# A change to a kernel

A Trainium2 kernel in Tile. Each change is traced through the code before it is run; then its result is given, and at the end why.

## The inputs

From the reference program:

~~~python
kernel_name = 'mk_conv_seq_d4_conv_nhwc192_0ccca6'
~~~

The reference program's inputs, by name, type and shape:

~~~text
x: float32 [8, 56, 56, 192]
L0_conv_bn1_g: float32 [96]
L0_conv_bn1_b: float32 [96]
L0_conv_bn1_m: float32 [96]
L0_conv_bn1_v: float32 [96]
L0_conv_bn2_g: float32 [96]
L0_conv_bn2_b: float32 [96]
L0_conv_bn2_m: float32 [96]
L0_conv_bn2_v: float32 [96]
L0_conv_bn3_g: float32 [96]
L0_conv_bn3_b: float32 [96]
L0_conv_bn3_m: float32 [96]
L0_conv_bn3_v: float32 [96]
L0_conv_conv1_w: float32 [3, 3, 96, 96]
L0_conv_conv1_b: float32 [96]
L0_conv_conv2_w: float32 [3, 3, 96, 96]
L0_conv_conv2_b: float32 [96]
L0_conv_conv3_w: float32 [1, 1, 96, 96]
L0_conv_conv3_b: float32 [96]
L0_conv_ln_g: float32 [96]
L0_conv_ln_b: float32 [96]
L0_conv_in_proj_w: float32 [384, 96]
L0_conv_conv2d_w: float32 [3, 3, 1, 192]
L0_conv_conv2d_b: float32 [192]
L0_conv_x_proj_w: float32 [4, 38, 192]
L0_conv_dt_proj_w: float32 [4, 192, 6]
L0_conv_dt_proj_b: float32 [4, 192]
L0_conv_A_logs: float32 [4, 192, 16]
L0_conv_Ds: float32 [4, 192]
L0_conv_out_norm_g: float32 [192]
L0_conv_out_norm_b: float32 [192]
L0_conv_out_proj_w: float32 [96, 192]
L1_conv_x_proj_weight: float32 [4, 44, 192]
L1_conv_dt_projs_weight: float32 [4, 192, 12]
L1_conv_dt_projs_bias: float32 [4, 192]
L1_conv_A_logs: float32 [768, 16]
L1_conv_Ds: float32 [768]
L1_conv_ln_weight: float32 [192]
L1_conv_ln_bias: float32 [192]
L2_conv_x_proj_weight: float32 [4, 44, 192]
L2_conv_dt_projs_weight: float32 [4, 192, 12]
L2_conv_dt_projs_bias: float32 [4, 192]
L2_conv_A_logs: float32 [768, 16]
L2_conv_Ds: float32 [768]
L2_conv_ln_weight: float32 [192]
L2_conv_ln_bias: float32 [192]
L3_conv_qkv_w: float32 [576, 192]
L3_conv_qkv_b: float32 [576]
L3_conv_proj_w: float32 [192, 192]
L3_conv_proj_b: float32 [192]
L3_conv_logit_scale: float32 [6, 1, 1]
L3_conv_cpb_w1: float32 [512, 2]
L3_conv_cpb_b1: float32 [512]
L3_conv_cpb_w2: float32 [6, 512]
L3_conv_norm1_w: float32 [192]
L3_conv_norm1_b: float32 [192]
L3_conv_norm2_w: float32 [192]
L3_conv_norm2_b: float32 [192]
L3_conv_fc1_w: float32 [768, 192]
L3_conv_fc1_b: float32 [768]
L3_conv_fc2_w: float32 [192, 768]
L3_conv_fc2_b: float32 [192]
~~~

## The kernel

This version passes the check below. Parts that the changes do not touch are left out, as marked.

~~~python
import math
from collections import deque
from contextlib import ExitStack
import numpy as np
import concourse.bass as bass
import concourse.tile as tile
from concourse import mybir
from concourse._compat import with_exitstack
from concourse.masks import make_identity
F32 = mybir.dt.float32
AF = mybir.ActivationFunctionType
ALU = mybir.AluOpType
AX = mybir.AxisListType
HW = 56
L = HW * HW
C = 192
CH = 96
T = 448
ROWS = T // HW
NR = L // T
TP = 112
N = 16
K = 4
CK = 784
NC = L // CK
HC = CK // 2
CW = CK // HW
G = 32
SN = 4
NSG = N // SN
NG = C // G * NSG
RANK = (6, 12, 12)
WS = 7
SS = 3
NW = HW // WS
WT = WS * WS
BT = NW * WT
HEADS = 6
HD = 32
FF = 768
EPS = 1e-5
LN_EXP = "natural_log_exp_and_others"
VECS = [(f"bn{i}_{s}", 1) for s in "gbmv" for i in (1, 2, 3)]
# ... lines 44 to 48 left out
VAT = {}
NV = 0
# ... lines 51 to 53 left out
class Unit:
    def __init__(self, g, k, i, n, o):
        self.g, self.k, self.i = g, k, i
        self.b, self.l = divmod(g, 3)
        self.first, self.last = n == 0, n == NC - 1
        self.begins, self.ends = o == 0, o == K - 1
        self.sums, self.next = {}, None
class Meter:
    def __init__(self, engine, load, at, fixed, slope):
        self.engine, self.load, self.at = engine, load, at
        self.fixed, self.slope = fixed, slope
    def __getattr__(self, name):
        call = getattr(self.engine, name)
        if name == "dma_start":
            return call
        def counted(out, *args, **k):
            n = 1
            for d in out.shape[1:]:
                n *= d
            self.load[self.at] += self.fixed + self.slope * n
            return call(out, *args, **k)
        return counted
class Engines:
    def __init__(self, nc):
        self.load = {"PE": 0.0, "ACT": 0.0, "DVE": 0.0, "POOL": 0.0}
        self.tensor = Meter(nc.tensor, self.load, "PE", 0.05, 0.0020)
        self.scalar = Meter(nc.scalar, self.load, "ACT", 0.07, 0.00108)
        self.vector = Meter(nc.vector, self.load, "DVE", 0.15, 0.00103)
        self.gpsimd = Meter(nc.gpsimd, self.load, "POOL", 0.18, 0.00213)
        self.sync = nc.sync
class Task:
    def __init__(self, work):
        self.work, self.at = work, 0
    def go(self, now):
        wait = next(self.work, None)
        if wait is None:
            return False
        self.at = now + wait
        return True
class Net:
    def __init__(self, ctx, tc, a, out):
        self.tc, self.nc, self.a, self.out = tc, tc.nc, a, out
        self.cp = ctx.enter_context(tc.tile_pool(name="const", bufs=1))
        self.dram = ctx.enter_context(tc.tile_pool(name="dram", bufs=1, space=bass.MemoryType.DRAM))
        self.dram2 = ctx.enter_context(
            tc.tile_pool(name="dram2", bufs=2, space=bass.MemoryType.DRAM)
        )
        ps = ctx.enter_context(tc.tile_pool(name="psp", bufs=1, space=bass.MemoryType.PSUM))
        self.banks = deque(ps.tile([128, 512], F32, name=f"ps_p{n}") for n in range(2))
        self.scans = ctx.enter_context(ExitStack())
        big = self.scans.enter_context(tc.tile_pool(name="big", bufs=1))
        acts = [big.tile([128, 2, L], F32, name=f"act{n}") for n in range(2)]
        self.bufs = [t[:CH] for t in acts]
        self.dtw = acts[0][CH:, 0, : 3 * K * C].rearrange("p (l k c) -> p l k c", l=3, k=K)
        self.ranks = acts[1][CH:, 0, :CK]
        self.constants(ctx)
        self.wout = self.const("wout", [CH, 2, C])
        ctx = self.scans
        self.psum = ctx.enter_context(tc.tile_pool(name="psum", bufs=2, space=bass.MemoryType.PSUM))
        self.psum1 = ctx.enter_context(tc.tile_pool(name="psum1", bufs=1, space=bass.MemoryType.PSUM))
        for n in (1, 2, 4):
            setattr(self, f"s{n}", ctx.enter_context(tc.tile_pool(name=f"s{n}", bufs=n)))
        self.s6 = ctx.enter_context(tc.tile_pool(name="s6", bufs=HCS))
        self.aux = [self.s1.tile([CH, 2, HC], F32, name=f"aux{n}") for n in range(2)]
        self.nc.gpsimd.memset(self.ranks[:1], 1.0)
        self.wprd = self.dram.tile([CH, 2, C], F32, name="wprd")
        self.wf2d = self.dram.tile([128, FF // 128, C], F32, name="wf2d")
        self.biasd = self.dram.tile([WT, 4, HEADS, WT], F32, name="biasd")
        self.done = set()
        self.nc = Engines(tc.nc)
        self.load = self.nc.load
        self.now, self.rank, self.asked, self.forced = 0, 0, [-9] * 3, False
        self.ahead, self.urgent, self.back = deque(), deque(), deque()
        self.u0, self.sz, self.xl, self.u3, self.bcd = {}, {}, {}, {}, {}
    def ps(self, tag, p=128, n=512):
        if tag == "y":
            t = self.psum1.tile([128, 1024], F32, name="ps_y")
        elif tag == "p":
            t = self.banks[0]
            self.banks.rotate()
        else:
            t = self.psum.tile([128, 1024], F32, name=f"ps_{tag}", tag=tag)
        return t[:p, :n]
    def v(self, name, c=0):
        return self.vt[:, VAT[name] + c : VAT[name] + c + 1]
    def const(self, name, shape, src=None):
        t = self.cp.tile(shape, F32, name=name)
        self.nc.sync.dma_start(out=t, in_=self.a[src or name])
        return t
    def constants(self, ctx):
        nc, cp = self.nc, self.cp
        self.vt = self.const("vec", [CH, NV])
        self.ident = cp.tile([128, 128], F32, name="ident")
        make_identity(nc, self.ident)
        self.ones = cp.tile([CH, CH], F32, name="ones")
        nc.vector.memset(self.ones, 1.0)
        self.eps = cp.tile([128, 1], F32, name="eps")
        nc.vector.memset(self.eps, EPS)
        self.blk = self.const("blk", [CH, CH])
        self.esum = cp.tile([128, G], F32, name="esum")
# ... lines 154 to 157 left out
        for l in range(3):
            R = RANK[l]
            wx = cp.tile([CH, 2, 2, 4 * N + 2 * R], F32, name=f"wx{l}")
# ... lines 161 to 175 left out
        with self.tc.tile_pool(name="setup", bufs=1) as sp:
            rstd = sp.tile([CH, 3], F32, name="rstd")
# ... lines 178 to 180 left out
            self.bns = cp.tile([CH, 3], F32, name="bns")
            self.bnb = cp.tile([CH, 3], F32, name="bnb")
            at = VAT["bn1_g"]
            nc.vector.tensor_mul(self.bns, self.vt[:, at : at + 3], rstd)
            t = sp.tile([CH, 3], F32, name="bnt")
# ... lines 186 to 192 left out
            self.dsum = dsum = cp.tile([CH, 3, 2], F32, name="dsum")
            self.A = []
            for l in range(3):
# ... lines 196 to 198 left out
                A = cp.tile([128, K, C // G, NSG], F32, name=f"A{l}")
# ... lines 200 to 207 left out
                A = A.rearrange("p k j s -> p (k j s)")
# ... lines 209 to 211 left out
            ls = sp.tile([CH, 2], F32, name="ls")
# ... lines 213 to 215 left out
            self.scm = cp.tile([CH, 2, 3], F32, name="scm")
# ... lines 217 to 221 left out
            self.ln1024 = cp.tile([CH, 1], F32, name="ln1024")
            nc.vector.memset(self.ln1024, 10.0 * math.log(2.0))
    def l3_constants(self):
        nc = self.nc
        NT = 169
        with self.tc.tile_pool(name="setup", bufs=1) as sp:
            mean = sp.tile([128, FF // 128], F32, name="wmean")
# ... lines 229 to 255 left out
            hid = sp.tile([128, 4, NT], F32, name="chid")
            scl = sp.tile([128, NT], F32, name="cscl")
# ... lines 258 to 273 left out
            bt = sp.tile([HEADS, NT], F32, name="btab")
# ... lines 275 to 280 left out
            btd = self.dram.tile([HEADS, 13, 13], F32, name="btd")
            nc.sync.dma_start(out=btd, in_=bt.rearrange("h (i j) -> h i j", i=13))
            bias = sp.tile([WT, 4, HEADS, WT], F32, name="bias")
# ... lines 284 to 302 left out
    def bank(self, spare=0):
        (p,) = yield from self.all_banks(1, spare)
        return p
    def all_banks(self, n, spare=0):
        rank = self.rank
        while len(self.banks) < n + spare or any(at >= self.now - 1 for at in self.asked[rank + 1 :]):
            self.asked[rank] = self.now
            yield 1
        self.asked[rank] = -9
        return [self.banks.popleft() for _ in range(n)]
    def free(self, p):
        self.banks.append(p)
    def use_ln_exp(self):
        self.tc.nc.scalar.preload_act_table_set(LN_EXP)
        self.load["ACT"] += 1.3
    def table_time(self):
        while self.step % 4 not in (1, 2) and not self.forced:
            yield 1
    def other_table(self, func, *tiles):
        yield from self.table_time()
        for t in tiles:
            self.nc.scalar.activation(t, t, func)
        self.use_ln_exp()
        self.load["ACT"] += 1.3
    def together(self, width, works):
        works = deque(works)
        tasks = []
        while works or tasks:
            while works and len(tasks) < width:
                tasks.append(Task(works.popleft()))
                tasks[-1].at = self.now
            for t in tasks:
                if t.at <= self.now:
                    tasks.remove(t)
                    if t.go(self.now):
                        tasks.append(t)
                    yield 0
                    break
            else:
                yield 1
    def affine(self, dst, src, w, b):
        self.nc.scalar.activation(dst, src, AF.Identity, bias=b, scale=w)
    def ln_cm(self, x, n, sq):
        nc = self.nc
        held = yield from self.bank()
        p = held[:CH, :n]
        for c in range(2):
            nc.tensor.matmul(p, self.ones, x[:, c, :], start=c == 0, stop=c == 1)
        yield LAG
        for c in range(2):
            nc.vector.scalar_tensor_tensor(x[:, c, :], p, -1.0 / C, x[:, c, :], ALU.mult, ALU.add)
        self.free(held)
        yield 1
        yield from self.to_norm(x, n, sq)
# ... lines 357 to 360 left out
        held = yield from self.bank()
# ... lines 362 to 372 left out
    def new_image(self, b):
        self.u0[b] = self.dram2.tile([CH, 2, L], F32, name="u0d")
        self.sz[b] = self.dram2.tile([CH, 2, L], F32, name="szd")
        self.xl[b] = self.dram2.tile([CH, 2, L], F32, name="xld")
    def tokens(self, pool, b, r, name, lo, hi):
        x = self.a["x"][b].rearrange("h w c -> (h w) c")
        t = pool.tile([TP, 4, hi - lo], F32, name=name)
        self.nc.sync.dma_start(
            out=t, in_=x[r * T : (r + 1) * T, lo:hi].rearrange("(i p) c -> p i c", p=TP)
        )
        return t
    def band(self, pads, r, write):
        write(pads[r % 3][..., 1 : 1 + ROWS, 1 : 1 + HW], slice(0, ROWS))
        if r:
            write(pads[(r - 1) % 3][..., 1 + ROWS : 2 + ROWS, 1 : 1 + HW], slice(0, 1))
        if r < NR - 1:
            write(pads[(r + 1) % 3][..., 0:1, 1 : 1 + HW], slice(ROWS - 1, ROWS))
    def bands(self, pool, name, shape):
        pads = [pool.tile([CH, *shape, ROWS + 2, HW + 2], F32, name=f"{name}{n}") for n in range(3)]
        for t in pads:
            for e in (0, HW + 1):
                self.nc.gpsimd.memset(t[..., e : e + 1], 0.0)
        self.nc.gpsimd.memset(pads[0][..., 0:1, :], 0.0)
        return pads
    def bottom(self, pads, r):
        if r == NR - 1:
            self.nc.gpsimd.memset(pads[r % 3][..., ROWS + 1 :, :], 0.0)
    def load_weights(self, pool, name, shape):
        t = pool.tile(shape, F32, name=name)
        self.nc.sync.dma_start(out=t, in_=self.a[name])
        return t
    def ssm_front(self, b):
        nc, tc = self.nc, self.tc
        u0, szd = self.u0[b], self.sz[b]
        with tc.tile_pool(name="f1", bufs=1) as f1, tc.tile_pool(name="f2", bufs=2) as f2:
            wdw = self.load_weights(f1, "wdw", [CH, 2, 9])
            win = self.load_weights(f1, "win", [CH, 2 * C])
            diag = f1.tile([CH, 2, 9, CH], F32, name="diag")
# ... lines 411 to 451 left out
            for r in range(NR + 1):
                sz = u = None
                if r < NR:
# ... lines 455 to 457 left out
                    mv = f2.tile([TP, 4, 2], F32, name="mv")
                    rs = f2.tile([TP, 4], F32, name="rs0")
                    for i in range(4):
                        st = f2.tile([TP, 6], F32, name="bnst")
# ... lines 462 to 482 left out
                    xnt = f1.tile([CH, T], F32, name="xnt")
# ... lines 484 to 487 left out
                    sz = f2.tile([CH, 2, T], F32, name="sz")
                    yield from self.together(2, [gate(xnt, r, e, sz) for e in range(4)])
                if r:
                    u = f2.tile([CH, 2, T], F32, name="uband")
# ... lines 492 to 501 left out
    def conv_front(self, b):
        nc, tc = self.nc, self.tc
        xld = self.xl[b]
        with tc.tile_pool(name="f1", bufs=1) as f1, tc.tile_pool(name="f2", bufs=2) as f2:
# ... lines 506 to 510 left out
            def conv(w, pads, r):
# ... lines 512 to 522 left out
                return p, held
            def first(r):
                tok = toks.popleft()
                if r + 1 < NR:
# ... lines 527 to 534 left out
                self.bottom(pad1, r)
                self.band(pad1, r, lambda dst, rows: self.affine(
                    dst, grid(p)[:, rows, :], self.bns[:, 0:1], self.bnb[:, 0:1]
                ))
                self.free(held)
                yield 1
            def second(r):
                p, held = yield from conv(wc1, pad1, r)
                self.bottom(pad2, r)
                self.band(pad2, r, lambda dst, rows: nc.scalar.activation(
                    dst, grid(p)[:, rows, :], AF.Relu,
                    bias=self.bnb[:, 1:2], scale=self.bns[:, 1:2],
                ))
                self.free(held)
                yield 1
            def third(r):
                p, held = yield from conv(wc2, pad2, r)
                y3 = f1.tile([CH, T], F32, name="y3")
# ... lines 553 to 557 left out
                xl = f2.tile([CH, 2, T], F32, name="xl")
                tok = self.tokens(f1, b, r, "tokx", 0, C)
                def last(c):
                    held = yield from self.bank()
                    p = held[:CH, :T]
# ... lines 563 to 577 left out
                    yield 1
                yield from self.together(2, [last(c) for c in range(2)])
                nc.sync.dma_start(out=xld[:, :, r * T : (r + 1) * T], in_=xl)
            toks = deque([self.tokens(f2, b, 0, "tokl", 0, CH)])
            yield 2
            for r in range(NR + 2):
                if r < NR:
                    yield from first(r)
                if 1 <= r <= NR:
                    yield from second(r - 1)
                if r >= 2:
                    yield from third(r - 2)
        self.done.add(("xl", b))
    def after(self, g, i):
        b, l = divmod(g, 3)
        if g >= 0:
            if l == 0:
                yield from self.wait(("sz", b), ("xl", b))
            yield from self.together(2, [self.after_half(g, 2 * i + q) for q in range(2)])
        if l == 2 or g < 0:
            if b + 1 < self.B:
                bands = range(i * CK // T, -(-(i + 1) * CK // T))
                yield from self.wait(*(("u0", b + 1, r) for r in bands))
                at = slice(i * CK, (i + 1) * CK)
                self.nc.sync.dma_start(
                    out=self.bufs[(g + 1) % 2][:, :, at], in_=self.u0[b + 1][:, :, at]
                )
            self.done.add(("u3", b, i))
        if g + 1 < 3 * self.B:
            yield from self.project(g + 1, 0, i)
    def after_half(self, g, q):
        nc = self.nc
        b, l = divmod(g, 3)
        at = slice(q * HC, (q + 1) * HC)
        y = self.bufs[(g + 1) % 2][:, :, at]
        aux = self.aux[q % 2]
        yield from self.ln_cm(y, HC, aux)
        if l == 2:
            w = aux.rearrange("p c (a b) -> p c a b", b=HW)
            for c in range(2):
                src = y[:, c, :].rearrange("p (a b) -> p a b", b=HW)
                for d, s in (
                    (slice(0, HW - SS), slice(SS, HW)), (slice(HW - SS, HW), slice(0, SS)),
                ):
                    self.affine(w[:, c, :, d], src[:, :, s], self.v("nw2", c), self.v("nb2", c))
# ... lines 623 to 630 left out
        if l == 0:
            yield 1
            for c in range(2):
                nc.gpsimd.tensor_mul(y[:, c, :], y[:, c, :], aux[:, c, :])
            yield 1
            nc.sync.dma_start(out=aux, in_=self.xl[b][:, :, at])
# ... lines 637 to 649 left out
    def project(self, g, par, i):
        nc = self.nc
        l = g % 3
        W = 4 * N + 2 * RANK[l]
        u = self.bufs[g % 2]
        if (g, par) not in self.bcd:
            self.bcd[g, par] = self.dram2.tile([W, L], F32, name=f"bcd{l}{par}")
        for q in range(2 * i, 2 * i + 2):
            held = yield from self.bank()
            p = held[:W, :HC]
            for c in range(2):
                nc.tensor.matmul(
                    p, self.wx[l][:, c, par, :], view(u, par, c, q * HC, HC),
                    start=c == 0, stop=c == 1,
                )
            yield LAG
            t = self.s2.tile([128, HC], F32, name="bcx")[:W]
            nc.scalar.copy(t, p)
            self.free(held)
            yield 1
            nc.sync.dma_start(out=self.bcd[g, par][:, q * HC : (q + 1) * HC], in_=t)
        self.done.add(("bc", g, par, i))
    def columns(self, g):
        for i in range(NC):
            yield from self.project(g, 1, i)
    def piece(self, queue, force=False):
        if not queue or (queue[0].at > self.now and not force) or queue[0].work.gi_running:
            return False
        task, rank = queue[0], self.rank
        self.forced = force
        self.rank = 2 if queue is self.ahead else int(queue is self.urgent)
        if not task.go(self.now):
            queue.remove(task)
        self.rank = rank
        return True
    def wait(self, *keys):
        while any(key not in self.done for key in keys):
            yield 1
    def need(self, *keys):
        for key in keys:
            while key not in self.done:
                queues = self.ahead, self.urgent, self.back
                assert any([self.piece(q, True) for q in queues]), key
                self.now += 1
    def run(self):
        nc = self.nc
        self.B = self.a["x"].shape[0]
        units = []
        for g in range(3 * self.B):
            for o, k in enumerate((0, 1, 3, 2) if g % 2 == 0 else (2, 1, 3, 0)):
                for n, i in enumerate(range(NC) if k < 2 else range(NC - 1, -1, -1)):
                    units.append(Unit(g, k, i, n, o))
        for n, U in enumerate(units[1:]):
            units[n].next = U
        self.ranked, self.ending = None, False
        self.use_ln_exp()
        self.new_image(0)
        self.back.append(Task(self.ssm_front(0)))
        self.back.append(Task(self.conv_front(0)))
        for i in range(NC):
            self.urgent.append(Task(self.after(-1, i)))
        self.urgent.append(Task(self.columns(0)))
        self.state = self.s1.tile([128, NG], F32, name="state")
        self.B_, self.C_, self.spread = {}, {}, {}
        steps = [
            (U, h, sg, j) for U in units for h in range(2) for sg in range(NSG) for j in range(3)
        ]
        S = len(steps)
        half = NG // 2
        self.step = 0
        self.ahead.append(Task(self.prepare(units[0], 0, 0)))
        self.need(("half", 0))
        self.ahead.append(Task(self.prepare(units[0], 1, half)))
        for sg in range(NSG):
            self.load_bc(units[0], sg)
        made, weighed, copies = {}, {}, deque()
        left = dict.fromkeys(self.load, 0.0)
        for s in range(S + 8):
            self.now += 1
            self.step = s
            for e in left:
                left[e] = min(left[e] + SPARE[e], MOST[e])
            t = s + half + 1
            if t < S and t % half == 0:
                self.ahead.append(Task(self.prepare(*steps[t][:2], t)))
            if s < S and s % half == 0:
                self.need(("half", s))
                U = steps[s][0]
                if s % (16 * NG) == 0:
                    if U.l == 0:
                        self.begin_image(U.b)
                    self.dd = self.s1.tile([CH, 2, CH], F32, name="dd")
                    for c in range(2):
                        nc.scalar.activation(
                            self.dd[:, c, :], self.ident[:CH, :CH], AF.Copy,
                            scale=self.dsum[:, U.l, c : c + 1],
                        )
            t = s - 2
            if 0 <= t < S and not steps[t][0].last:
                U, h, sg, j = steps[t]
                end = CK - 1 if U.k < 2 else 0
                nc.scalar.copy(self.at_state(h, sg, j), made[t][:, end : end + 1])
            made.pop(t, None)
            if s < S:
                made[s] = self.make(*steps[s])
            t = s - 1
            if 0 <= t < S:
                U, h, sg, j = steps[t]
                x, db = made[t]
                pool = t % 4 == 3
                hc = self.s6.tile([128, CK], F32, name="hc")
                hs = hc if pool else x
                sense = slice(None) if U.k < 2 else slice(None, None, -1)
                nc.vector.tensor_tensor_scan(
                    hs[:, sense], x[:, sense], db[:, sense],
                    0.0 if U.first else self.at_state(h, sg, j), ALU.mult, ALU.add,
                )
                if not pool:
                    nc.vector.tensor_mul(hc, hs, self.C_[U, sg])
                made[t] = hs
                weighed[t] = hc
            t = s - 2
            if 0 <= t < S and t % 4 == 3:
                U, h, sg, j = steps[t]
                nc.gpsimd.tensor_mul(weighed[t], weighed[t], self.C_[U, sg])
            t = s - 4
            if 0 <= t < S and t % 3 == 2:
                U, h, sg, j = steps[t]
                self.add_up(U, h, sg, [weighed.pop(t - 2 + d) for d in range(3)])
                if sg == NSG - 1:
                    copies.append((s + 2, U, h))
            if copies and copies[0][0] <= s:
                self.merge(*copies.popleft()[1:])
            before = dict(self.load)
            while self.piece(self.ahead):
                pass
            self.spend(left, before)
            for queue in (self.urgent, self.back):
                while min(left["PE"], left["ACT"]) > 0.0 and self.piece(queue):
                    before = self.spend(left, before)
            t = s - 4
            if 0 <= t < S and t % NG >= half and t % 3 == 2:
                n = t // NG + 1
                if n < len(units):
                    self.load_bc(units[n], t % half // 3)
        while copies:
            self.merge(*copies.popleft()[1:])
        while any([self.piece(self.urgent, True), self.piece(self.back, True)]):
            self.now += 1
        self.ending = True
        self.scans.close()
        with self.tc.tile_pool(name="pst", bufs=1, space=bass.MemoryType.PSUM) as ps:
            self.banks += [ps.tile([128, 512], F32, name=f"ps_t{n}") for n in range(6)]
            self.back.append(Task(self.attention_block(self.B - 1, ENDS)))
            while self.piece(self.back, True):
                self.now += 1
        self.in_order()
    def spend(self, left, before):
        for e in left:
            left[e] -= self.load[e] - before[e]
        return dict(self.load)
    def in_order(self):
        last = {}
        for ins in self.tc.nc.cur_bb.bb.instructions:
            if ins.engine in last:
                self.tc.add_manual_dep(
                    ins, last[ins.engine].name,
                    mybir.DependencyInfo(mybir.DependencyClass.NoSync, mybir.DependencyReason.DATA),
                    reason="order",
                )
            last[ins.engine] = ins
    def at_state(self, h, sg, j):
        n = (h * 3 + j) * NSG + sg
        return self.state[:, n : n + 1]
    def begin_image(self, b):
        self.u3[b] = self.dram2.tile([CH, 2, L], F32, name="u3d")
        if b + 1 < self.B:
            self.new_image(b + 1)
            self.back.append(Task(self.ssm_front(b + 1)))
        if b:
            self.back.append(Task(self.attention_block(b - 1)))
        if b + 1 < self.B:
            self.back.append(Task(self.conv_front(b + 1)))
        if b == 0:
            self.back.append(Task(self.l3_constants()))
    def load_bc(self, U, sg):
        rows = self.bcd[U.g, U.k % 2][:, U.i * CK : (U.i + 1) * CK]
        for j, to, name in ((0, self.B_, "bt"), (1, self.C_, "ct")):
            at = (U.k // 2) * 2 * N + j * N + sg * SN
            t = self.s4.tile([128, CK], F32, name=name)
            self.nc.sync.dma_start(
                out=t, in_=rows[at : at + SN].unsqueeze(0).to_broadcast([G, SN, CK])
            )
            to[U, sg] = t
    def prepare(self, U, h, start):
        nc = self.nc
        l, k, i = U.l, U.k, U.i
        R = RANK[l]
        if h == 0:
            self.need(("bc", U.g, k % 2, i))
            if self.load_ranks(U):
                yield 1
        delta = self.s2.tile([CH, CK], F32, name="delta")
        ps = yield from self.all_banks(2)
        for q in range(2):
            nc.tensor.matmul(
                ps[q][:CH, :HC], self.dtw[: R + 1, l, k, CH * h : CH * h + CH],
                self.ranks[: R + 1, q * HC : (q + 1) * HC], start=True, stop=True,
            )
        yield LAG
        yield from self.table_time()
        for q in range(2):
            nc.scalar.activation(
                delta[:, q * HC : (q + 1) * HC], ps[q][:CH, :HC], AF.Softplus
            )
            self.free(ps[q])
        self.use_ln_exp()
        self.load["ACT"] += 1.3
        yield 0
        if h == 1 and U.next and ("bc", U.next.g, U.next.k % 2, U.next.i) in self.done:
            self.load_ranks(U.next)
        du = self.s1.tile([CH, CK], F32, name="du")
        spread = []
        for j in range(3):
            while j and self.step < start - 4 + j:
                yield 1
            out = {}
            for t, name in ((du, "usp"), (delta, "dsp")) if j else ((delta, "dsp"), (du, "usp")):
                if t is du and j == 0:
                    yield 1
                    nc.gpsimd.tensor_mul(
                        like(du, k), like(delta, k), view(self.bufs[U.g % 2], k, h, i * CK, CK)
                    )
                s = self.s4.tile([128, CK], F32, name=name)
                nc.sync.dma_start(
                    out=s, in_=t[G * j : G * j + G, :].unsqueeze(1).to_broadcast([G, SN, CK])
                )
                out[name] = s
            self.spread[U, h, j] = out["dsp"], out["usp"]
            yield 0
        self.done.add(("half", start))
    def load_ranks(self, U):
        if self.ranked is U:
            return False
        self.ranked = U
        R = RANK[U.l]
        at = 4 * N + (U.k // 2) * R
        self.nc.sync.dma_start(
            out=self.ranks[1 : 1 + R],
            in_=self.bcd[U.g, U.k % 2][at : at + R, U.i * CK : (U.i + 1) * CK],
        )
        return True
    def make(self, U, h, sg, j):
        d, ub = self.spread[U, h, j]
        if sg == NSG - 1:
            del self.spread[U, h, j]
        x = self.ps("x", 128, CK)
        col = U.k * NG + (h * 3 + j) * NSG + sg
        self.nc.scalar.activation(x, d, AF.Exp, scale=self.A[U.l][:, col : col + 1])
        db = self.s4.tile([128, CK], F32, name="db")
        self.nc.gpsimd.tensor_mul(db, ub, self.B_[U, sg])
        return x, db
    def add_up(self, U, h, sg, hcs):
        nc = self.nc
        k, i = U.k, U.i
        u, y = self.bufs[U.g % 2], self.bufs[(U.g + 1) % 2]
        if sg == 0:
            p = self.ps("y", CH, 1024).rearrange("p (q n) -> p q n", q=2)[:, :, :HC]
            for q in range(2):
                w, t = (self.dd[:, h, :], u) if U.begins else (self.ident[:CH, :CH], y)
                nc.tensor.matmul(
                    p[:, q, :], w, view(t, k, h, i * CK + q * HC, HC), start=True, stop=False
                )
            U.sums[h] = p
        p = U.sums[h]
        for q in range(2):
            for j, hc in enumerate(hcs):
                nc.tensor.matmul(
                    p[G * j : G * j + G, q, :], self.esum, hc[:, q * HC : (q + 1) * HC],
                    start=False, stop=sg == NSG - 1,
                )
    def merge(self, U, h):
        k, i, p = U.k, U.i, U.sums[h]
        y = self.bufs[(U.g + 1) % 2]
        if k % 2 == 0:
            dst = y[:, h, i * CK : (i + 1) * CK].rearrange("p (q n) -> p q n", q=2)
        else:
            dst = view(y, k, h, i * CK, CK).rearrange("p (q a) b -> p q a b", q=2)
            p = p.rearrange("p q (a b) -> p q a b", b=HW)
        self.nc.scalar.copy(dst, p)
        if h and U.ends:
            self.urgent.append(Task(self.after(U.g, i)))
            if U.last and U.g + 1 < 3 * self.B:
                self.urgent.append(Task(self.columns(U.g + 1)))
    def attention_block(self, b, ways=1):
        with ExitStack() as ctx:
            pool = lambda n, bufs: ctx.enter_context(self.tc.tile_pool(name=n, bufs=bufs))
            q = pool("qw", 1)
            wqkv = self.load_weights(q, "wqkv", [CH, 2, 3 * C])
            wpr = q.tile([CH, 2, C], F32, name="wpr")
            self.nc.sync.dma_start(out=wpr, in_=self.wprd)
            f1b = self.load_weights(q, "f1b", [128, FF // 128])
            yield from self.together(ways, [
                self.rows(b, range(n, NW, ways), wqkv, wpr, f1b, pool(f"q1{n}", 1), pool(f"q2{n}", 2))
                for n in range(ways)
            ])
    def rows(self, b, wis, wqkv, wpr, f1b, q1, q2):
        nc = self.nc
        def load(wi):
            lo = (wi * WS + SS) * HW
            need = {lo // CK, (lo + BT - 1) // CK % NC}
            while any(("u3", b, i) not in self.done for i in need):
                yield 1
            x = q1.tile([CH, 2, BT], F32, name="xb")
            n = min(BT, L - lo)
            nc.sync.dma_start(out=x[:, :, :n], in_=self.u3[b][:, :, lo : lo + n])
            if n < BT:
                nc.sync.dma_start(out=x[:, :, n:], in_=self.u3[b][:, :, : BT - n])
            yield 2
            return x
        wis = list(wis)
        stored = []
        x = yield from load(wis[0])
        for n, wi in enumerate(wis):
            bias = q1.tile([WT, 2, HEADS, WT], F32, name="biasl")
# ... lines 975 to 977 left out
            for half in range(2):
                wf1.append(q2.tile([CH, 2, FF // 2], F32, name="wf1", tag="wf"))
                at = slice(half * FF // 2, (half + 1) * FF // 2)
                nc.sync.dma_start(out=wf1[half], in_=self.a["wf1"][:, :, at])
            yield from self.together(
                2, [self.attention(x, wi, bias, wqkv, wpr, q1, q2, stored), *stored]
            )
            o = yield from self.mlp(x, f1b, wf1, q1, q2)
            if n + 1 < len(wis):
                x = yield from load(wis[n + 1])
            stored.append(self.store(o, wi, b, q1, stored))
        yield from stored[0]
    def attention(self, x, wi, bias, wqkv, wpr, q1, q2, stored):
        nc = self.nc
        qn = q1.tile([128, 6 * BT], F32, name="qn", tag="wide")[:CH]
        natural = lambda t: t.rearrange("p (a w b) -> p a w b", w=NW, b=WS)
        windowed = lambda t: t.rearrange("p (w a b) -> p a w b", w=NW, b=WS)
        win = lambda t, w: natural(t)[:, :, w, :]
        def normed(c, j, name):
            held = yield from self.bank()
# ... lines 998 to 1002 left out
            t = q2.tile([CH, BT], F32, name="qk", tag="vt")
            t, sq = (kn[:, c], t) if j else (t, qn[:, 3 * c * BT : (3 * c + 1) * BT])
            nc.scalar.activation(t, p, AF.Identity, bias=self.v(name, c))
            self.free(held)
# ... lines 1007 to 1030 left out
        def windows():
            for c in range(2):
                nc.scalar.copy(windowed(xw[:, c]), natural(x[:, c]))
                yield 0
# ... lines 1035 to 1037 left out
        kn = q1.tile([128, 2, BT], F32, name="kn")[:CH]
        xw = q1.tile([CH, 2, BT], F32, name="xw", tag="proj")
        yield from self.together(3, [*(normed(c, 1, "kb") for c in range(2)), windows()])
        yield 1
        def pair(w0):
            s = q2.tile([128, HEADS, WT], F32, name="s")
            mx = q2.tile([128, HEADS], F32, name="mx")
            sm = q2.tile([128, HEADS], F32, name="sm")
# ... lines 1046 to 1099 left out
            vt = q2.tile([WT, 2, C], F32, name="vt")
            self.copied(vt, p)
            self.free(held)
            pts = q2.tile([WT, HEADS, 2 * WT], F32, name="pt")
# ... lines 1104 to 1133 left out
        yield from self.together(2, [pair(w) for w in range(0, NW, 2)])
        o = q1.tile([CH, 2, BT], F32, name="ao", tag="kn")
        def project(c):
            held = yield from self.bank()
            p = held[:CH, :BT]
            for i in range(2):
                nc.tensor.matmul(
                    p, wpr[:, i, CH * c : CH * c + CH], xw[:, i, :], start=i == 0, stop=i == 1
                )
            yield LAG
            nc.scalar.activation(
                natural(o[:, c, :]), windowed(p), AF.Identity, bias=self.v("pb", c)
            )
            self.free(held)
        yield 1
        yield from self.together(2, [project(c) for c in range(2)])
        yield 1
        sq = q1.tile([128, 6 * BT], F32, name="asq", tag="wide")[:CH, : 2 * BT]
        sq = sq.rearrange("p (c n) -> p c n", c=2)
        yield from self.block_norm(o, "n1", x, x, sq)
    def copied(self, dst, src):
        (self.nc.vector.tensor_copy if self.ending else self.nc.scalar.copy)(dst, src)
    def scaled(self, dst, src, by):
        if self.ending:
            self.nc.vector.tensor_scalar(dst, src, by, None, ALU.mult)
        else:
            self.nc.scalar.activation(dst, src, AF.Copy, scale=by)
    def shifted(self, dst, src, by, other=True):
        if self.ending and other:
            self.nc.vector.tensor_scalar(dst, src, by, None, ALU.add)
        else:
            self.nc.scalar.activation(dst, src, AF.Identity, bias=by)
    def block_norm(self, o, name, x, dst, sq):
# ... lines 1167 to 1174 left out
        for c in range(2):
            self.nc.gpsimd.tensor_add(dst[:, c, :], x[:, c, :], o[:, c, :])
            yield 1
        yield 1
    def mlp(self, x, f1b, wf1, q1, q2):
        nc = self.nc
        M = FF // 128
        hid = q1.tile([128, M * BT], F32, name="hid", tag="wide")[:, : M * BT]
        hid = hid.rearrange("p (m n) -> p m n", m=M)
        def expand(m):
            held = yield from self.bank()
            p = held[:, :BT]
            for c in range(2):
                nc.tensor.matmul(
                    p, wf1[m // 3][:, c, 128 * (m % 3) : 128 * (m % 3) + 128], x[:, c, :],
                    start=c == 0, stop=c == 1,
                )
            yield LAG
            self.shifted(hid[:, m, :], p, f1b[:, m : m + 1], m % 2)
            self.free(held)
        yield from self.together(2, [expand(m) for m in range(M)])
        wf2 = []
        for c in range(2):
            wf2.append(q2.tile([128, M, CH], F32, name="wf2", tag="wf"))
# ... lines 1199 to 1201 left out
        o = q1.tile([CH, 2, BT], F32, name="proj")
# ... lines 1203 to 1215 left out
        sq = q1.tile([CH, 2, BT], F32, name="bsq", tag="kn")
        yield from self.block_norm(o, "n2", x, o, sq)
        return o
    def store(self, o, wi, b, q1, stored):
        nc = self.nc
        ot = q1.tile([128, 2 * BT], F32, name="ot", tag="kn")[: 2 * HW]
        def store(a):
            n = min(2, WS - a) * HW
            held = yield from self.bank()
            p = held[:n, :C]
# ... lines 1226 to 1230 left out
            t = ot[:n, a // 2 * C : a // 2 * C + C]
            nc.scalar.copy(t, p)
            self.free(held)
            yield 1
# ... lines 1235 to 1238 left out
                nc.sync.dma_start(out=self.out[b, i, :SS, :], in_=row[HW - SS :])
        yield from self.together(2, [store(a) for a in range(0, WS, 2)])
        stored.clear()
LAG = 1
HCS = 8
ENDS = 5
SPARE = {"PE": 2.8, "ACT": 2.2, "DVE": 1.2, "POOL": 1.5}
MOST = {"PE": 3.4, "ACT": 2.5, "DVE": 1.6, "POOL": 3.0}
def view(t, k, c, i, n):
    if k % 2 == 0:
        return t[:, c, i : i + n]
    return t.rearrange("p c (h w) -> p c w h", w=HW)[:, c, i // HW : (i + n) // HW, :]
def like(t, k):
    return t if k % 2 == 0 else t.rearrange("p (a b) -> p a b", b=HW)
@with_exitstack
def tile_net(ctx: ExitStack, tc: tile.TileContext, a, out):
    Net(ctx, tc, a, out).run()
def shape_constants():
# ... lines 1257 to 1260 left out
    sel = np.zeros((CH, 4, 128), f)
    for piece in range(3):
        for s in range(4):
            sel[piece * 32 + 8 * s + p // N, s, p] = 1
    q = np.arange(CH)
    blk = (q[:, None] // HD == q[None, :] // HD).astype(f)
    hm = (q[:, None] // HD == np.arange(3)[None, :]).astype(f)
    ch = np.arange(-(WS - 1), WS, dtype=f)
    t = np.stack(np.meshgrid(ch, ch, indexing="ij"), axis=-1)
# ... lines 1270 to 1273 left out
    img = np.zeros((HW, HW), f)
    parts = (slice(0, -WS), slice(-WS, -SS), slice(-SS, None))
    for i, hs in enumerate(parts):
        for j, ws in enumerate(parts):
            img[hs, ws] = 3 * i + j
    mw = img.reshape(NW, WS, NW, WS).transpose(0, 2, 1, 3).reshape(-1, WT)
    am = np.where(mw[:, None, :] != mw[:, :, None], -100.0, 0.0).astype(f)
    mask = np.ascontiguousarray(am[[NW - 1, NW * (NW - 1), NW * NW - 1]].transpose(1, 0, 2))
    return {"esum": esum, "sel": sel, "blk": blk, "tab": tab, "mask": mask}, hm
def laid_out(i):
    a, hm = shape_constants()
    g = lambda l, n: np.asarray(i[f"L{l}_conv_{n}"])
    a["x"] = np.asarray(i["x"])
    def halves(m):
        return np.moveaxis(m.reshape(2, CH, *m.shape[1:]), 0, 1)
# ... lines 1289 to 1307 left out
    names += [("x_proj_weight", "dt_projs_weight", "dt_projs_bias", "ln_weight", "ln_bias")] * 2
    for l, (xw, dw, db, nw, nb) in enumerate(names):
        a[f"wx{l}"] = halves(g(l, xw).transpose(2, 0, 1))
        a[f"dtw{l}"] = g(l, dw).transpose(2, 0, 1)
# ... lines 1312 to 1338 left out
def kernel(**inputs):
# ... lines 1340 to 1343 left out
    a = {
        n: nc.dram_tensor(f"in_{n}", m.shape, mybir.dt.from_np(m.dtype), kind="ExternalInput").ap()
        for n, m in arrays.items()
    }
    out = nc.dram_tensor("out", arrays["x"].shape, F32, kind="ExternalOutput").ap()
# ... lines 1349 to 1353 left out
~~~

## The check

Each version is built for the chip and then run in the instruction-level simulator with its race detector on. The run must end, and the outputs must be finite and agree with the reference within bounds. A version can fail by a data race, a semaphore race, a deadlock, NaN or inf, wrong values, a read of memory that it has not written, or a refusal by the build. The simulator fills memory that was never written with NaN and refuses most reads of bytes that still belong to an earlier tile. Tile gives a tile its slot at its first write; tiles of one tag take their slots in the order in which the code first writes them, while other ready work may be reordered; a deadlock over slots is found when the kernel is built.

## Change 1, to the kernel above

~~~diff
--- before.py
+++ after.py
@@ -70,14 +70,14 @@
             n = 1
             for d in out.shape[1:]:
                 n *= d
-            self.load[self.at] += self.fixed + self.slope * n
+            self.load[self.at] += self.fixed + self.slope * n + 0.28 * ("accum_out" in k)
             return call(out, *args, **k)
         return counted
 class Engines:
     def __init__(self, nc):
         self.load = {"PE": 0.0, "ACT": 0.0, "DVE": 0.0, "POOL": 0.0}
         self.tensor = Meter(nc.tensor, self.load, "PE", 0.05, 0.0020)
-        self.scalar = Meter(nc.scalar, self.load, "ACT", 0.07, 0.00108)
+        self.scalar = Meter(nc.scalar, self.load, "ACT", 0.17, 0.00092)
         self.vector = Meter(nc.vector, self.load, "DVE", 0.15, 0.00103)
         self.gpsimd = Meter(nc.gpsimd, self.load, "POOL", 0.18, 0.00213)
         self.sync = nc.sync
@@ -316,12 +316,13 @@
         self.tc.nc.scalar.preload_act_table_set(LN_EXP)
         self.load["ACT"] += 1.3
     def table_time(self):
-        while self.step % 4 not in (1, 2) and not self.forced:
+        while self.step % 8 not in WIDE and not self.forced:
             yield 1
     def other_table(self, func, *tiles):
         yield from self.table_time()
         for t in tiles:
             self.nc.scalar.activation(t, t, func)
+            self.split()
         self.use_ln_exp()
         self.load["ACT"] += 1.3
     def together(self, width, works):
@@ -602,6 +603,7 @@
                 self.nc.sync.dma_start(
                     out=self.bufs[(g + 1) % 2][:, :, at], in_=self.u0[b + 1][:, :, at]
                 )
+                yield 3
             self.done.add(("u3", b, i))
         if g + 1 < 3 * self.B:
             yield from self.project(g + 1, 0, i)
@@ -716,7 +718,7 @@
         ]
         S = len(steps)
         half = NG // 2
-        self.step = 0
+        self.step, self.between, self.latest = 0, None, 0
         self.ahead.append(Task(self.prepare(units[0], 0, 0)))
         self.need(("half", 0))
         self.ahead.append(Task(self.prepare(units[0], 1, half)))
@@ -724,12 +726,52 @@
             self.load_bc(units[0], sg)
         made, weighed, copies = {}, {}, deque()
         left = dict.fromkeys(self.load, 0.0)
+        def scan(t):
+            if not 0 <= t < S:
+                return
+            U, h, sg, j = steps[t]
+            x, db = made[t]
+            hs = x
+            if t % 8 in POOLED:
+                hs = weighed[t] = self.s6.tile([128, CK], F32, name="hc")
+            sense = slice(None) if U.k < 2 else slice(None, None, -1)
+            nc.vector.tensor_tensor_scan(
+                hs[:, sense], x[:, sense], db[:, sense],
+                0.0 if U.first else self.at_state(h, sg, j), ALU.mult, ALU.add,
+            )
+            made[t] = hs
+        def keep(t):
+            if 0 <= t < S and not steps[t][0].last:
+                U, h, sg, j = steps[t]
+                end = CK - 1 if U.k < 2 else 0
+                nc.scalar.copy(self.at_state(h, sg, j), made[t][:, end : end + 1])
+        def weigh(t):
+            if not 0 <= t < S:
+                return
+            U, h, sg, j = steps[t]
+            if t % 8 in POOLED:
+                nc.gpsimd.tensor_mul(weighed[t], weighed[t], self.C_[U, sg])
+            else:
+                hc = weighed[t] = self.s6.tile([128, CK], F32, name="hc")
+                nc.vector.tensor_mul(hc, made[t], self.C_[U, sg])
+        def pieces():
+            left["ACT"] += OPEN[at]
+            before = dict(self.load)
+            if copies and copies[0][0] <= s:
+                self.merge(*copies.popleft()[1:])
+            while self.piece(self.ahead):
+                pass
+            before = self.spend(left, before)
+            for queue in (self.urgent, self.back):
+                while min(left["PE"], left["ACT"]) > 0.0 and self.piece(queue):
+                    before = self.spend(left, before)
         for s in range(S + 8):
             self.now += 1
             self.step = s
             for e in left:
-                left[e] = min(left[e] + SPARE[e], MOST[e])
-            t = s + half + 1
+                if e != "ACT":
+                    left[e] = min(left[e] + SPARE[e], MOST[e])
+            t = s + half + EARLY
             if t < S and t % half == 0:
                 self.ahead.append(Task(self.prepare(*steps[t][:2], t)))
             if s < S and s % half == 0:
@@ -744,49 +786,36 @@
                             self.dd[:, c, :], self.ident[:CH, :CH], AF.Copy,
                             scale=self.dsum[:, U.l, c : c + 1],
                         )
+            at = s % 8
+            if at in PAIRED:
+                scan(s - 1)
+                pieces()
+                keep(s - 1)
             t = s - 2
-            if 0 <= t < S and not steps[t][0].last:
-                U, h, sg, j = steps[t]
-                end = CK - 1 if U.k < 2 else 0
-                nc.scalar.copy(self.at_state(h, sg, j), made[t][:, end : end + 1])
-            made.pop(t, None)
+            if t % 8 not in POOLED:
+                weigh(t)
             if s < S:
                 made[s] = self.make(*steps[s])
-            t = s - 1
-            if 0 <= t < S:
-                U, h, sg, j = steps[t]
-                x, db = made[t]
-                pool = t % 4 == 3
-                hc = self.s6.tile([128, CK], F32, name="hc")
-                hs = hc if pool else x
-                sense = slice(None) if U.k < 2 else slice(None, None, -1)
-                nc.vector.tensor_tensor_scan(
-                    hs[:, sense], x[:, sense], db[:, sense],
-                    0.0 if U.first else self.at_state(h, sg, j), ALU.mult, ALU.add,
-                )
-                if not pool:
-                    nc.vector.tensor_mul(hc, hs, self.C_[U, sg])
-                made[t] = hs
-                weighed[t] = hc
-            t = s - 2
-            if 0 <= t < S and t % 4 == 3:
-                U, h, sg, j = steps[t]
-                nc.gpsimd.tensor_mul(weighed[t], weighed[t], self.C_[U, sg])
-            t = s - 4
-            if 0 <= t < S and t % 3 == 2:
-                U, h, sg, j = steps[t]
-                self.add_up(U, h, sg, [weighed.pop(t - 2 + d) for d in range(3)])
-                if sg == NSG - 1:
-                    copies.append((s + 2, U, h))
-            if copies and copies[0][0] <= s:
-                self.merge(*copies.popleft()[1:])
-            before = dict(self.load)
-            while self.piece(self.ahead):
-                pass
-            self.spend(left, before)
-            for queue in (self.urgent, self.back):
-                while min(left["PE"], left["ACT"]) > 0.0 and self.piece(queue):
-                    before = self.spend(left, before)
+            self.latest = s
+            if t % 8 in POOLED:
+                keep(t)
+            t = s - BEHIND
+            if t % 8 in POOLED:
+                weigh(t)
+            made.pop(t, None)
+            for t in (s - SUMS - 1, s - SUMS):
+                if 0 <= t < S and t % 3 == 2 and (t % 8 in POOLED) == (t < s - SUMS):
+                    U, h, sg, j = steps[t]
+                    self.add_up(U, h, sg, [weighed.pop(t - 2 + d) for d in range(3)])
+                    if sg == NSG - 1:
+                        copies.append((t + SUMS + 2, U, h))
+            if at not in PAIRED:
+                left["ACT"] = min(left["ACT"], 0.0) if at in SHORT else 0.0
+                scan(s - 1)
+                if at not in SHORT:
+                    self.between = lambda: keep(s - 1)
+                pieces()
+                self.split()
             t = s - 4
             if 0 <= t < S and t % NG >= half and t % 3 == 2:
                 n = t // NG + 1
@@ -804,6 +833,10 @@
             while self.piece(self.back, True):
                 self.now += 1
         self.in_order()
+    def split(self):
+        if self.between:
+            between, self.between = self.between, None
+            between()
     def spend(self, left, before):
         for e in left:
             left[e] -= self.load[e] - before[e]
@@ -848,8 +881,10 @@
         if h == 0:
             self.need(("bc", U.g, k % 2, i))
             if self.load_ranks(U):
-                yield 1
+                yield RANKS
         delta = self.s2.tile([CH, CK], F32, name="delta")
+        while self.step % 8 not in PREPARE and not self.forced:
+            yield 1
         ps = yield from self.all_banks(2)
         for q in range(2):
             nc.tensor.matmul(
@@ -863,6 +898,7 @@
                 delta[:, q * HC : (q + 1) * HC], ps[q][:CH, :HC], AF.Softplus
             )
             self.free(ps[q])
+            self.split()
         self.use_ln_exp()
         self.load["ACT"] += 1.3
         yield 0
@@ -871,12 +907,12 @@
         du = self.s1.tile([CH, CK], F32, name="du")
         spread = []
         for j in range(3):
-            while j and self.step < start - 4 + j:
+            while j and self.latest < start - 4 + j:
                 yield 1
             out = {}
             for t, name in ((du, "usp"), (delta, "dsp")) if j else ((delta, "dsp"), (du, "usp")):
                 if t is du and j == 0:
-                    yield 1
+                    yield PRODUCT
                     nc.gpsimd.tensor_mul(
                         like(du, k), like(delta, k), view(self.bufs[U.g % 2], k, h, i * CK, CK)
                     )
@@ -939,6 +975,7 @@
         self.nc.scalar.copy(dst, p)
         if h and U.ends:
             self.urgent.append(Task(self.after(U.g, i)))
+            self.urgent[-1].at = self.now + MERGED
             if U.last and U.g + 1 < 3 * self.B:
                 self.urgent.append(Task(self.columns(U.g + 1)))
     def attention_block(self, b, ways=1):
@@ -1242,7 +1279,19 @@
 LAG = 1
 HCS = 8
 ENDS = 5
-SPARE = {"PE": 2.8, "ACT": 2.2, "DVE": 1.2, "POOL": 1.5}
+SUMS = 4
+BEHIND = 3
+POOLED = 2, 7
+PAIRED = 2, 5, 7
+OPEN = {0: 1.1, 1: 1.4, 2: 1.4, 3: 1.1, 4: 1.4, 5: 1.4, 6: 1.5, 7: 1.5}
+SHORT = 0, 3
+WIDE = 1, 4, 6
+PREPARE = 3, 4, 5, 0, 7
+EARLY = 4
+RANKS = 1
+MERGED = 3
+PRODUCT = 2
+SPARE = {"PE": 3.4, "ACT": 2.2, "DVE": 1.2, "POOL": 1.5}
 MOST = {"PE": 3.4, "ACT": 2.5, "DVE": 1.6, "POOL": 3.0}
 def view(t, k, c, i, n):
     if k % 2 == 0:
~~~

### Trace

1. The hunks, in order.
- `Meter.counted` and the ACT constants: only the load estimates used for pacing.
- `table_time`: window becomes `step % 8 in WIDE` = 1, 4, 6. `other_table` calls `self.split()`.
- `after`: `yield 3` after the `u0` load into `bufs`.
- `run`: adds `between` and `latest`; the helpers `scan`, `keep`, `weigh`, `pieces`; `EARLY` = 4. The loop is reordered. Touched: PSUM tag `x` (2 slots), tag `y` (1), `hc` (8), `state`.
- `prepare`: `RANKS`, a `PREPARE` gate, a `split`, `latest` in place of `step`, `PRODUCT`. Touched: `dsp`/`usp` (4 slots), `delta` (2), `du` (1), `ranks`.
- `merge`: the new `after` task gets `at = now + MERGED`.
- Constants.

2. Sizes. G=32, so NG = 6*4 = 24, half = 12, NC = 4, and S = 1152*B, a multiple of 8. At every unit start, s % 8 is 0; at every half start it is 0 or 4.

3. Does every step get exactly one `keep`? Paired iterations (at 2, 5, 7) keep t%8 = 1, 4, 6. Iterations 1, 4, 6 set `between`, giving t%8 = 0, 3, 5. The SHORT iterations 0 and 3 scan t%8 = 7 and 2 without a keep. Those two are kept by `if t % 8 in POOLED: keep(t)` with t = s-2, at 1 and 4. All eight residues are covered once.

4. The lambda reads `s` late. It is consumed either by a `split` inside `pieces()` or by `self.split()` right after it, both in the same iteration, and `split` clears it first. During `need(("half", s))`, `between` is None. It is also initialised before the first `need`, so no attribute is missing.

5. Is the pooled state saved before it is overwritten? Take t=2: the scan at s=3 writes `hc`, keep at s=4 copies its end column, and `weigh` at s=5 (`s - BEHIND`) multiplies in place. Take t=7: scan 8, keep 9, weigh 10. The save comes first in the code, and Tile orders the write after that read. The state column is next read 24 steps later.

6. `made` lifetimes: an unpooled `weigh(s-2)` reads `made[s-2]`, and the pop removes `s-3`. A pooled weigh uses only `weighed`, filled at its scan. Negative t and t ≥ S are stopped by guards in all three helpers.

7. PSUM tag `x` has two slots, so x(s) takes the slot of x(s-2). For unpooled s-2, readers are scan and keep in iteration s-1, and `weigh(s-2)`, which stands before `self.make` in iteration s. For pooled s-2 the last reader of x is the scan in iteration s-1; its keep after `make` reads `hc`. For example at s=2: scan(1), pieces, keep(1), weigh(0), make(2). No reader of the old tile follows the new write, so no slot cycle.

8. `hc` count. A group ending at t is summed at t+4, or t+5 if t is pooled. Before the sum at t+5, tiles t-2 through t+3 exist, which is 6; at t+4 there are 5. A pooled allocation in iteration s comes from the scan after the sum, since at 0 and 3 are unpaired. The peak stays under 8.

9. The selector `(t % 8 in POOLED) == (t < s - SUMS)` picks s-5 only when pooled and s-4 only when not: each group exactly once. All three members are weighed by t+3. The last, t = S-1, is residue 7 and is summed at S+4, inside S+8.

10. Tag `y` has one slot. The merge is due at t+6. The previous half ends at 12m-1, so its merge runs in iteration 12m+5. The next `sg == 0` sum, ending at 12m+2, runs at 12m+6 or 12m+7. At m=0 of a unit, t=2 is pooled: 7 against 5. At 14: 18 against 17. Merge always precedes, and y regions re-read by the next direction are likewise merged.

11. Tag `ct`: `load_bc` for sg 0 runs at the end of s=18 (t=14). The last readers are steps 12 to 14, weighed by 17. For sg 3 it runs at 27, last weigh at 26. These hold.

12. The suspicious place is the earlier `prepare`, with `dsp` slots. For a half starting at N, the j=0 tile takes the slot of the j=2 tile two halves back, whose last reader is make(N-13). Nothing in the j loop waits for j=0. Could the DMA precede that make? The previous prepare finishes no earlier than `latest` = N-14, since its j=2 waits for that, and `piece` serves only `queue[0]`. N-14 mod 8 is 2 or 6, outside PREPARE. N-13 mod 8 is 3 or 7, outside WIDE, so Softplus and `dsp` come later than make(N-13). Forcing does not bypass this: a forced `ahead` head happens only in `need(("half", ...))`, when that head is the very half wanted.

13. For j=1, the slot's last reader is make(N-3), and the wait is `latest < start - 4 + j`, that is N-3. For j=2 it is N-2 against make(N-2). In a paired iteration, pieces run before `make(s)`, yet `latest` is still s-1, because `self.latest = s` follows the make. Using `step` would have been one early; `latest` is exact. At N the forced `need` sees latest = N-1, at least N-2, so no endless loop. The first half sees latest 0 against negative bounds.

14. Inputs of the early prepare. The task for start 24 is appended at s=8 and is head by s=12; its `need(("bc", ...))` precedes the `load_bc` at 18. Across g, the order ends with k=2 going 3..0 and the next g begins with i=3, whose `after` was queued about 66 steps earlier. `need` ignores `at`, so MERGED and `yield 3` cannot trip the assertion. `project` still adds the `bc` key after the `u0` load in program order. The `ranks` row is overwritten for `U.next` only after the h=1 matmuls.

15. Operands: `keep` through ACT copies to SBUF; the gpsimd multiply touches `hc` and `ct`, both SBUF; the scan has one PSUM input, as its `db` is SBUF. ACT and DVE on one `x` tile are ordered by Tile's bank tracking. The Copy in `split` between table functions needs no special set, per the Trainium skill's ScalarE page, where copy is in every set. `in_order` follows code order, which all dependencies above follow.

16. Left-out lines of `after_half`, `gate`, `pair` and others call `other_table` or hold banks; they are not judged. In printed lines, forced pieces still leave `table_time`.

17. Weighing: no fault follows from the steps. The riskiest new access is the early `dsp`/`usp` DMA into reused slots, closed by `while j and self.latest < start - 4 + j:` and, for j=0, by the PREPARE and WIDE gates. The forecast is that the version passes.

Verdict before the run: it passes the check (chance of passing: 88 in 100).

### Result

The version passed the check.

## Why change 1 passed

A near version deadlocked:

~~~text
DeadlockException: Deadlock detected!
Tile usp_681 (needed by I-682, InstDMACopy from kernel.py::917) is waiting for a slot of tag 'usp' (without tag= or offset=, a tile's tag is its name) of pool 's4' (bufs=4); all of that tag's slots are held by usp_529, usp_537, usp_640, usp_671.
If the tiles on a line above must be live at the same time, raise bufs= for their tag or give some of them another tag.
  line 1392, in kernel: with tile.TileContext(nc) as tc:
~~~

From that version to this one (the hunks that bear on the fault; 7 others are left out):

~~~diff
--- before.py
+++ after.py
@@ -719,5 +719,5 @@
         S = len(steps)
         half = NG // 2
-        self.step, self.between = 0, None
+        self.step, self.between, self.latest = 0, None, 0
         self.ahead.append(Task(self.prepare(units[0], 0, 0)))
         self.need(("half", 0))
@@ -797,4 +797,5 @@
             if s < S:
                 made[s] = self.make(*steps[s])
+            self.latest = s
             if t % 8 in POOLED:
                 keep(t)
@@ -905,10 +908,10 @@
         spread = []
         for j in range(3):
-            while j and self.step < start - 4 + j:
+            while j and self.latest < start - 4 + j:
                 yield 1
             out = {}
             for t, name in ((du, "usp"), (delta, "dsp")) if j else ((delta, "dsp"), (du, "usp")):
                 if t is du and j == 0:
-                    yield 1
+                    yield PRODUCT
                     nc.gpsimd.tensor_mul(
                         like(du, k), like(delta, k), view(self.bufs[U.g % 2], k, h, i * CK, CK)
~~~

The easiest place to break is the DMA that fills `usp` and `dsp` in `prepare`. Each tag has four slots and each half uses three tiles. So tile j=1 of the half starting at N reuses the slot last read by `make(N-3)`, and tile j=2 the slot last read by `make(N-2)`.

In iterations `PAIRED = 2, 5, 7` the code calls `pieces()` before `made[s] = self.make(*steps[s])`. N mod 8 is 0 or 4, so N-3 can be residue 5 and N-2 residue 2, both paired.

The near version waited on `self.step < start - 4 + j`. `step` already equals s while `make(s)` is still to be issued, so the DMA was written ahead of the slot's last reader. Its message fits: `usp_681` waits while four `usp` tiles hold the slots. At j of 1 or 2 `usp` is written before `dsp`, so `usp` would stop first. The message names no reader. Likely it is the `make` multiply, with j=2.

This version sets `self.latest = s` after the make and waits on `self.latest < start - 4 + j`. The rule, that in a kernel whose `in_order` keeps every engine in code order a tile's reader must be issued before the write that takes its slot if that reader depends on that write or on work queued behind it, comes from the code and the message.

The trace in hindsight. The forecast was right. Step 13 decided it: it names N-3 and N-2, the make that follows `pieces()`, and says `step` "would have been one early", which is the near version's deadlock. Step 12 closes j=0 by the gates, and its residues recount correctly.

Step 14 is false in "the order ends with k=2 going 3..0 and the next g begins with i=3". That holds for even g only. Odd g ends with k=0 going 0..3, and the next begins at i=0. The argument survives, because the first chunk needed is again the first one finished.

Step 16 rests on left-out lines. The pass settles that doubt for the simulator only; chip behaviour is not run.

To carry over. When generator work that refills rotating slots is moved ahead of the loop's own reader in some iterations, check that its wait tests a counter set after that reader is issued, not the loop index.
